# A change to a kernel

A Trainium2 kernel in raw Bass. Each change is traced through the code before it is run; then its result is given, and at the end why.

## The inputs

From the reference program:

~~~python
kernel_name = 'mk_prb_d1_jaxref_r8_3d9be5'
~~~

The reference program's inputs, by name, type and shape:

~~~text
L0_attn_x: float32 [16, 256, 128]
L0_attn_Wq: float32 [8, 8]
L0_attn_Wk: float32 [8, 8]
L0_attn_Wv: float32 [8, 8]
L0_ffn_gate_w: float32 [128, 16]
L0_ffn_gate_b: float32 [16]
L0_ffn_w1: float32 [16, 128, 176]
L0_ffn_b1: float32 [16, 176]
L0_ffn_w3: float32 [16, 128, 176]
L0_ffn_b3: float32 [16, 176]
L0_ffn_w2: float32 [16, 176, 128]
L0_ffn_b2: float32 [16, 128]
L0_ffn_sw1: float32 [128, 352]
L0_ffn_sb1: float32 [352]
L0_ffn_sw3: float32 [128, 352]
L0_ffn_sb3: float32 [352]
L0_ffn_sw2: float32 [352, 128]
L0_ffn_sb2: float32 [128]
~~~

## The kernel

This version passes the check below. Parts that the changes do not touch are left out, as marked.

~~~python
import concourse.bass as bass
from concourse import mybir
from contextlib import ExitStack
ALU = mybir.AluOpType
ACT = mybir.ActivationFunctionType
AX = mybir.AxisListType
F32 = mybir.dt.float32
F32R = mybir.dt.float32r
BF16 = mybir.dt.bfloat16
I32 = mybir.dt.int32
U32 = mybir.dt.uint32
P = 128
C, T = 16, 256
N = C * T
NT = N // P
GT = 4
NG = NT // GT
GW = GT * P
QT = 2 * GT
POOLED = (4, 5)
HT = NT // 2
H, D = 16, 8
NE, F = 16, 176
FH = F // 2
FP = 96
SP3 = 112
F2 = 2 * F
SF = 352
SCH = [(0, 128), (128, 128), (256, 96)]
NB = len(SCH)
NS = (2 * N + NE * (P - 1)) // P
UN = 12
HELD = 4
ROW = P + 16
TOK, CWT = P + 1, P + 2
RS = N // P + 1
ND = NS - 2 * N // P
NSL = NE * RS + ND
NZ = NE + ND
CL, NC = 2, NT // 2
YX = 8
DONE = (HT, HT + 8, HT + 12, HT + 14, NT)
LV = len(DONE) + 1
TAIL = tuple((c, 2) for c in range(0, C - 2, 2)) + ((C - 2, 1), (C - 1, 1))
LOOP_ADDS = (0, 1, 2, 3, 4)
TAIL_PE = 5
TAIL_DVE = (6, 7, 8)
ADD_AT = (58, 59, 61, 62, 64, 65, 67, 68, 70, 71, 73, 74, 76, 77, 79, 80, 81, 81, 82, 82)
COVER = tuple((2 * t * P + NE * (P - 1)) // P for t in DONE)
FETCH = {59: 0, 61: 1, 63: 2, 65: 3, 74: 4, 76: 5}
FINAL = {6: 3, 7: 4, 8: 5}
LOOPED = 60
NW = 11
KEPT = 4
RAW = 8
WP = P - 1
EARLY = ((2, 3), (5, 6))
EG = 7
G_BANK = (4, 7)
PACE_UP = {0: 4, 1: 5, 4: 6, 14: 8, 18: 9, 20: 10, 23: 11, 25: 12, 27: 13, 42: 16, 43: 17, 48: 18, 49: 19, 54: 20, 56: 21, 58: 22, 59: 23, 62: 24}
PACE_Y = {12: 1, 17: 2, 22: 3, 28: 4, 29: 5, 34: 6, 35: 7, 37: 8}
PACE_W = {21: 1, 24: 2, 26: 3, 31: 4, 40: 5, 44: 6, 50: 7, 53: 8, 57: 9, 60: 10}
PACE_Z = {10: 1, 16: 2, 39: 4, 46: 5, 52: 6}
EPS = 1e-5
BIG = 3.0e38
WQ = NE * F2 // NW
NBIAS = NE * F2
K_ID, K_BLK, K_U, K_ONE = 0, 128, 256, 384
K_REV = 512
K_SLOT = K_REV + NE
K_EOFF = K_SLOT + 1
K_TOK = K_EOFF + NE
K_TOK2 = K_TOK + NT
K_PAD = K_TOK2 + NT
K_FOLD = K_PAD + NZ
K_RND = K_FOLD + P
K_STEP = K_RND + LV * NE
K_GW = K_STEP + LV * NE
K_GB = K_GW + NE
K_SB = K_GB + NE
K_HL = K_SB + 2 * NB
K_FIN = K_HL + NE
K_FINB = K_FIN + UN
KW = K_FINB + UN
WARM = 9
NY = 2 * N + NZ * P
class Chain:
    def __init__(self, eng, sem):
        self.eng, self.sem, self.base, self.n = eng, sem, 0, 0
    def did(self, ins):
        ins.then_inc(self.sem, 1)
        self.n += 1
    def sync(self, ins=None):
        if ins is not None:
            self.did(ins)
        self.eng.wait_ge(self.sem, self.base + self.n)
    def turn(self, start, it, per):
        self.base, self.n = start + it * per, 0
    def after(self, total):
        self.base, self.n = 0, total
def build(nc, d):
    ctx = ExitStack()
    with ctx:
        def sb(name, shape, dt=F32):
            return ctx.enter_context(nc.sbuf_tensor(name, shape, dt))
        def sem(name):
            return ctx.enter_context(nc.semaphore(name))
        xslot = nc.dram_tensor("xslot", (NSL * P, ROW), F32).ap()
        ydram = nc.dram_tensor("ydram", (NY, P), F32).ap()
        vdram = nc.dram_tensor("vdram", (1, C * P), F32).ap()
        bdram = nc.dram_tensor("bdram", (2, NBIAS), F32).ap()
# ... lines 112 to 114 left out
        X = sb("X", [P, NT, P])
        XR = sb("XR", [P, NT, ROW])
# ... lines 117 to 133 left out
        fw = sb("fw", [P, NE * (F2 + 2 * P)])
        w13 = fw[:, 0:NE * F2]
        w2 = fw[0:FP, NE * F2:NE * (F2 + 2 * P)]
        braw = sb("braw", [P, NBIAS // P])
        bhi = sb("bhi", [P, NBIAS // P], F32R)
        blo = sb("blo", [P, NBIAS // P], F32R)
        w13h = sb("w13h", [P, NE * F2], F32R)
        w13l = sb("w13l", [P, NE * F2], F32R)
        rxh = sb("rxh", [P, 2, P], F32R)
        rxl = sb("rxl", [P, 2, P], F32R)
        sc = sb("sc", [P, NT * H])
        sd = sb("sd", [P, C, 2 * H])
        pr = sb("pr", [P, C, 2 * H])
        alt = sb("alt", [P, NT, 2])
        mbf = sb("mbf", [P, 2, NE, HT], BF16)
        cum = sb("cum", [P, 2, NE, HT], BF16)
        gate = sb("gate", [P, 8, NT * NE])
        lg, ex, lg2, m1, m2, eq = (gate[:, k].rearrange("p (t e) -> p t e", e=NE) for k in range(6))
        keep = gate[:, 7, 0:NE * HT].rearrange("p (e t) -> p e t", t=HT)
# ... lines 153 to 155 left out
        mxa = sb("mxa", [P, 2 * H])
# ... lines 157 to 161 left out
        emi = sb("emi", [2, NS], I32)
# ... lines 163 to 167 left out
        vS = sb("vS", [C, P])
        def landing(c, w):
            flat, n = (XR[:].rearrange("p t r -> p (t r)"), c) if c < YX else (xnT, c - YX)
            return flat[:, n * 2 * CL * P:(n + w) * 2 * CL * P].rearrange("p (t k e) -> p t k e", k=2, e=P)
        RX = fw[:, 0:UN * ROW].rearrange("p (u r) -> p u r", r=ROW)
        prod_w = prod[:].rearrange("p b w -> p (b w)")
        sg = prod_w[:, 2 * P:2 * P + 2 * F].rearrange("p (b w) -> p b w", b=2)
        ra = prod_w[:, 2 * P + 2 * F:2 * P + 4 * F].rearrange("p (b w) -> p b w", b=2)
        Wk = fw[:, UN * ROW:UN * ROW + (UN + 4) * P]
        yb = Wk[:, 0:UN * P].rearrange("p (u e) -> p u e", e=P)
        raT = Wk[0:FH + 1, UN * P:(UN + 4) * P].rearrange("p (b w) -> p b w", b=2)
        PS = ctx.enter_context(nc.psum_tensor("PS", [P, 8, 512], F32))
        MX, MX2, R1, R2, SUM, CW1, CW2 = range(7)
        ident = kc[:, K_ID:K_ID + P]
        rev_b = kc[:, K_REV:K_REV + NE].rearrange("p (a e) -> p a e", a=1).to_broadcast([P, HT, NE])
        def over_e(col):
            return col.rearrange("p (t a) -> p t a", a=1).to_broadcast([P, HT, NE])
# ... lines 185 to 195 left out
        s_at, s_ax = sem("s_at"), sem("s_ax")
        k_s1, k_r1 = (sem(n) for n in ("k_s1", "k_r1"))
        d_sc = [[[sem(f"d_sc{k}{h}{q}") for q in range(2)] for h in range(2)] for k in range(2)]
        d_rx = [sem(f"d_rx{u}") for u in range(UN)]
        d_y = [sem(f"d_y{u}") for u in range(UN)]
        r_tp, r_xh, r_xl, r_up, r_sg, r_a, r_at, r_att, r_dn, r_y = (
            sem(n) for n in ("r_tp", "r_xh", "r_xl", "r_up", "r_sg", "r_a", "r_at", "r_att", "r_dn", "r_y"))
# ... lines 203 to 207 left out
        s_w, s_wh, s_wl = sem("s_w"), sem("s_wh"), sem("s_wl")
        s_f1, s_f2 = sem("s_f1"), sem("s_f2")
        x_v = d["x"].rearrange("(c p b) e -> p c (b e)", p=P, b=CL)
        out_v = d["out"].rearrange("(c p b) e -> p c (b e)", p=P, b=CL)
        y_v = ydram[0:2 * N, :].rearrange("(p t k) e -> p t k e", t=NT, k=2)
        xs_v = xslot.rearrange("(s p) r -> s p r", p=P)
        def steps(run, between={}):
            for j in range(-1, NS + 4):
                if j in between:
                    between[j]()
                run(j)
        def has(j):
            return 0 <= j < NS
        block = ctx.enter_context(nc.Block(no_gpsimd_drain=True))
        @block.sync
        def _(sp):
            def load_x(g):
                sp.dma_start(X[:, g * GT:(g + 1) * GT, :].rearrange("p (c b) e -> p c (b e)", b=CL),
                             x_v[:, g * GT // CL:(g + 1) * GT // CL, :]).then_inc(l_x[g], 16)
# ... lines 227 to 240 left out
            sp.dma_start(w13, d["w13"]).then_inc(l_w13, 16)
            sp.dma_start(w2, d["w2"]).then_inc(l_w2, 16)
            sp.wait_ge(k_bl, 1)
            for k, part in enumerate((bhi, blo)):
# ... lines 245 to 249 left out
            for e in range(NE):
                sp.reg_load(pad, padr[0:1, e:e + 1])
                row = sp.snap(pad, min_val=e * RS * P, max_val=e * RS * P + N)
                sp.dma_start(xslot[bass.ds(row, P), :], fz_v[:, e, :]).then_inc(d_fill, 16)
            sp.wait_ge(d_vs, 16)
            sp.wait_ge(s_idx, 4)
            sp.wait_ge(s_cw, 4)
            sp.dma_start(Vb.rearrange("p c e -> p (c e)"), vdram.to_broadcast([P, C * P])).then_inc(d_vb, 16)
            sp.wait_ge(d_bst, 32)
            sp.wait_ge(d_fill, 16 + 16 * NE)
            sp.dma_start(w13h[WP:P, :].bitcast(F32), bdram[0:1, :]).then_inc(d_bup, 16)
            sp.wait_ge(s_sm, 2 * NB)
            sp.dma_start(w13l[WP:P, :].bitcast(F32), bdram[1:2, :]).then_inc(d_bup, 16)
            def scattered(h):
                for k in range(2):
                    for q in range(2):
                        sp.wait_ge(d_sc[k][h][q], 16 * QT)
            held = [sp.alloc_register(f"slot{v}") for v in range(HELD)]
            def load(j, u, used):
                at = slice(j, j + 1) if isinstance(j, int) else bass.ds(j, 1)
                sp.reg_load(held[u % HELD], emi[1:2, at])
                if used is not None:
                    sp.wait_ge(d_y[u], 16 * used)
                sl = sp.snap(held[u % HELD], min_val=0, max_val=NSL - 1)
                sp.dma_start(RX[:, u, :], xs_v[bass.ds(sl, 1)].rearrange("s p r -> p (s r)")).then_inc(d_rx[u], 16)
            sp.wait_ge(s_w, KEPT)
            sp.wait_ge(s_em, 1)
# ... lines 277 to 287 left out
            def fetch(i):
                c, w = TAIL[i]
                sp.dma_start(landing(c, w), y_v[:, c * CL:(c + w) * CL, :, :]).then_inc(d_yl[i], 16)
# ... lines 291 to 298 left out
            def landed(i):
                for j in range(NS - UN, COVER[FINAL[i] - 1]):
                    sp.wait_ge(d_y[j % UN], last[i][j])
            def store_added(i):
                c, w = TAIL[i]
                sp.wait_ge(s_l2, 2 * LOOP_ADDS.index(i) + 2)
                sp.dma_start(out_v[:, c:c + w, :],
                             X[:, c * CL:(c + w) * CL, :].rearrange("p (c b) e -> p c (b e)", b=CL)).then_inc(d_o, 16)
# ... lines 307 to 323 left out
        def _(pool):
            ch = Chain(pool, cp)
            def gate():
                pool.sem_inc(p_gate, 1)
            ch.sync(pool.memset(keep, 1.0))
            pool.memset(keep[:, :, 0:1], 0.0).then_inc(k_keep, 1)
            pool.memset(fz, 0.0).then_inc(k_fz, 1)
            pool.memset(XR[:, :, CWT + 1:ROW], 0.0)
            pool.memset(XR[:, :, P:P + 1], 1.0)
            pool.wait_ge(l_kc, 16)
            pool.tensor_copy(lbf[:], kc[:, K_U:K_U + P])
            pool.tensor_copy(eob[:], kc[0:2, K_HL:K_HL + NE])
            pool.tensor_copy(obf[:], kc[:, K_ONE:K_ONE + P]).then_inc(k_bf, 1)
            pool.wait_ge(k_fz, 1)
            pool.tensor_copy(fz.rearrange("p (s r) -> p s r", r=ROW)[:, :, TOK:TOK + 1].bitcast(I32),
                             kc[:, K_PAD:K_PAD + NZ].bitcast(I32).rearrange("p (s a) -> p s a", a=1)).then_inc(k_fz, 1)
            ch.did(pool.tensor_copy(XR[:, :, TOK:TOK + 1].bitcast(I32),
                                    kc[:, K_TOK:K_TOK + NT].bitcast(I32).rearrange("p (s a) -> p s a", a=1)))
            ch.did(pool.tensor_copy(alt[:, :, 0:1].bitcast(I32),
                                    kc[:, K_TOK2:K_TOK2 + NT].bitcast(I32).rearrange("p (s a) -> p s a", a=1)))
            pool.wait_ge(l_ws, 16)
            pool.tensor_tensor(wbd[:], wbd[:], kc[:, K_BLK:K_BLK + P].rearrange("p (a b) -> p a b", a=1)
                               .to_broadcast([P, 3, P]), ALU.mult).then_inc(k_wbd, 1)
            for g in POOLED:
                pool.wait_ge(s_rs, g // 2 + 1)
                for t in range(g * GT, (g + 1) * GT):
                    ins = pool.tensor_scalar(XR[:, t, 0:P], X[:, t, :], mv[:, t, 0:1], rstd[:, t:t + 1],
                                             ALU.subtract, ALU.mult)
                ins.then_inc(s_xp, 1)
            ch.sync()
            n = 0
            for h in range(2):
                for k in range(2):
                    pool.wait_ge(s_idx, 2 * h + k + 1)
                    pool.wait_ge(s_cw, 2 * h + k + 1)
                    for q in range(2):
                        part = slice(h * HT + q * QT, h * HT + (q + 1) * QT)
                        if k == 1:
                            pool.wait_ge(d_sc[0][h][q], 16 * QT)
                            ch.sync(pool.tensor_copy(XR[:, part, TOK:CWT + 1], alt[:, part, :]))
                        for t in range(part.start, part.stop):
                            if n in PACE_UP:
                                pool.wait_ge(s_up, PACE_UP[n])
                            if n in PACE_Y:
                                pool.wait_ge(s_y, PACE_Y[n])
                            if n in PACE_W:
                                pool.wait_ge(s_w, PACE_W[n])
                            if n in PACE_Z:
                                pool.wait_ge(s_z, PACE_Z[n])
                            pool.indirect_dma_start(xslot, bass.IndirectOffsetOnAxis(ap=idx[:, k, t:t + 1], axis=0),
                                                    XR[:, t, :], None).then_inc(d_sc[k][h][q], 16)
                            n += 1
            def run(j):
                if has(j - 3):
                    v = (j - 3) % UN
                    pool.wait_ge(r_y, j - 2)
                    gate()
                    pool.indirect_dma_start(ydram, bass.IndirectOffsetOnAxis(ap=RX[:, v, TOK:TOK + 1].bitcast(I32), axis=0),
                                            yb[:, v, :], None).then_inc(d_y[v], 16)
            steps(run)
        @block.vector
        def _(dve):
            ch = Chain(dve, cd)
            def stats(g):
                dve.wait_ge(l_x[g], 16)
                for t in range(g * GT, (g + 1) * GT):
                    ins = dve.bn_stats(st[:, t, :], X[:, t, :])
                ch.sync(ins)
                for t in range(g * GT, (g + 1) * GT):
                    ins = dve.bn_aggr(mv[:, t, :], st[:, t, :])
                ins.then_inc(s_var, 1)
            def invert(q):
                dve.wait_ge(s_std, q + 1)
                v = rstd[:, q * QT:(q + 1) * QT]
                dve.reciprocal(v, v).then_inc(s_rs, 1)
            def norm(g):
                dve.wait_ge(s_rs, g // 2 + 1)
                for t in range(g * GT, (g + 1) * GT):
                    ins = dve.tensor_scalar(XR[:, t, 0:P], X[:, t, :], mv[:, t, 0:1], rstd[:, t:t + 1],
                                            ALU.subtract, ALU.mult)
                ins.then_inc(s_xn, 1)
            def half(h):
                return slice(h * HT, (h + 1) * HT)
            def flat(v, h):
                return v[:, half(h)].rearrange("p t e -> p (t e)")
            def first(h):
                v = half(h)
                at = PS[:, G_BANK[h], 0:HT * NE].rearrange("p (t e) -> p t e", e=NE)
                dve.wait_ge(s_gl, (h + 1) * NG // 2)
                ch.sync(dve.tensor_reduce(sm[:, MX, v], at, AX.X, ALU.max))
                dve.tensor_tensor(lg[:, v], at, over_e(sm[:, MX, v]), ALU.subtract).then_inc(s_dl, 1)
                dve.wait_ge(s_dl, h + 1)
                ch.sync(dve.scalar_tensor_tensor(out=eq[:, v], in0=lg[:, v], scalar=0.0, in1=rev_b,
# ... lines 417 to 419 left out
                ch.sync(dve.scalar_tensor_tensor(out=flat(lg2, h), in0=flat(m1, h), scalar=-BIG, in1=flat(lg, h),
                                                 op0=ALU.mult, op1=ALU.add))
            def second(h):
                v = half(h)
                dve.tensor_reduce(sm[:, MX2, v], lg2[:, v], AX.X, ALU.max).then_inc(s_m2, 1)
                dve.wait_ge(s_m2, h + 1)
                ch.sync(dve.tensor_tensor(eq[:, v], lg2[:, v], over_e(sm[:, MX2, v]), ALU.is_equal))
                ch.sync(dve.tensor_tensor(eq[:, v], eq[:, v], rev_b, ALU.mult))
            def third(h):
                v = half(h)
                ch.sync(dve.tensor_reduce(sm[:, R2, v], eq[:, v], AX.X, ALU.max))
                ch.sync(dve.tensor_tensor(m2[:, v], over_e(sm[:, R2, v]), rev_b, ALU.is_equal))
                ch.sync(dve.tensor_tensor(mbf[:, h], m1[:, v].rearrange("p t e -> p e t"),
                                          m2[:, v].rearrange("p t e -> p e t"), ALU.add))
            def weigh(h):
                v = half(h)
                dve.wait_ge(s_exg, 2 * h + 2)
                ch.sync(dve.tensor_reduce(sm[:, SUM, v], ex[:, v], AX.X, ALU.add))
                dve.reciprocal(XR[:, v, CWT:CWT + 1], sm[:, SUM, v].rearrange("p (t a) -> p t a", a=1)).then_inc(s_cw, 1)
                dve.wait_ge(s_cw, 2 * h + 1)
                dve.tensor_tensor(alt[:, v, 1:2], sm[:, CW2, v].rearrange("p (t a) -> p t a", a=1),
                                  XR[:, v, CWT:CWT + 1], ALU.mult).then_inc(s_cw, 1)
            def rank(h):
                dve.wait_ge(k_keep, 1)
                dve.tensor_tensor_scan(cum[:, h].rearrange("p e t -> p (e t)"), keep.rearrange("p e t -> p (e t)"),
                                       mbf[:, h].rearrange("p e t -> p (e t)"), 0.0, ALU.mult, ALU.add).then_inc(s_cum, 1)
            def index(k, h):
                v = half(h)
# ... lines 448 to 484 left out
            def slot_table():
# ... lines 486 to 504 left out
                ch.sync(dve.tensor_scalar(slf[:, 0:1], slf[:, 0:1], float(NE - 1), None, ALU.min))
                dve.tensor_tensor(slf[:, 1:2], slf[:, 1:2], slot_no, ALU.add).then_inc(s_sl, 1)
            def final_waits():
                reach = se[0:1, 1, :].rearrange("p (k e) -> p k e", e=NE)[:, LV - len(FINAL):LV, NE - 1:NE].to_broadcast([1, len(FINAL), UN])
# ... lines 509 to 511 left out
                dve.scalar_tensor_tensor(out=fin[:].rearrange("p (k j) -> p k j", j=UN),
                                         in0=finf[:].rearrange("p (k j) -> p k j", j=UN), scalar=16.0, in1=base,
                                         op0=ALU.mult, op1=ALU.add).then_inc(s_fin, 1)
            def slots():
                dve.wait_ge(s_slt, 1)
                dve.tensor_copy(emi[:], PS[0:2, 4, LV * NE:LV * NE + NS]).then_inc(s_em, 1)
            def gated(g, b):
                for c, (_, m) in enumerate(SCH):
                    dve.wait_ge(s_si, g * NB + c + 1)
                    dve.tensor_tensor(sS[0:m, b, c, :], sS[0:m, b, c, :], sG[0:m, b, c, :], ALU.mult).then_inc(s_sm, 1)
            def gated_up(g, c):
                m, k, b = SCH[c][1], (c + g) % 2, g % 2
                dve.wait_ge(s_sg, g * NB + c + 2 * NB + 1)
                dve.scalar_tensor_tensor(out=sS[0:m, b, c, :], in0=PS[0:m, 2 + k, :], scalar=sbc[0:m, c, 1:2],
                                         in1=sS[0:m, b, c, :], op0=ALU.add, op1=ALU.mult).then_inc(s_sm, 1)
            def add_z(g):
                dve.wait_ge(s_z, g + 1)
                v = X[:, g * GT:(g + 1) * GT, :].rearrange("p t e -> p (t e)")
                dve.tensor_tensor(v, PS[:, 5 if g < 2 else 4, :], v, ALU.add).then_inc(s_za, 1)
            def attend(g, z_in):
                for k in range(2):
                    c = g * 2 + k
                    prv = PS[:, 6, c * 2 * H:(c + 1) * 2 * H].rearrange("p (b h) -> p b h", b=2).rearrange(
                        "p b (h a) -> p b h a", a=1).to_broadcast([P, 2, H, D])
                    vbv = Vb[:, c:c + 1, :].rearrange("p a (h e) -> p a h e", h=H).to_broadcast([P, 2, H, D])
                    ins = dve.tensor_tensor(PS[:, 7, k * 2 * P:(k + 1) * 2 * P].rearrange("p (b h e) -> p b h e", b=2, h=H),
                                            prv, vbv, ALU.mult)
                ins.then_inc(s_at, 1)
                dve.wait_ge(s_at, g + 1)
                if z_in:
                    dve.wait_ge(s_za, g + 1)
                v = X[:, g * GT:(g + 1) * GT, :].rearrange("p t e -> p (t e)")
                dve.tensor_tensor(v, PS[:, 7, :], v, ALU.add).then_inc(s_ax, 1)
                dve.wait_ge(s_ax, g + 1)
            def score(g):
                dve.wait_ge(s_y, g + 1)
                if g >= 2:
                    ch.sync()
                dve.tensor_tensor(prod[:, g % 2, :].rearrange("p (t e) -> p t e", t=GT),
                                  PS[:, 6 + g % 2, :].rearrange("p (t e) -> p t e", t=GT),
                                  XR[:, g * GT:(g + 1) * GT, 0:P], ALU.mult).then_inc(s_pr, 1)
            def tally(g):
                dve.wait_ge(s_pr, g + 1)
                ch.did(dve.tensor_reduce(sc[:, g * GT * H:(g + 1) * GT * H],
                                         prod[:, g % 2, :].rearrange("p (r d) -> p r d", d=D), AX.X, ALU.add))
            def split(q):
                dve.wait_ge(s_wh, q + 1)
                cols = slice(q * WQ, (q + 1) * WQ)
                dve.tensor_tensor(w13l[0:WP, cols], PS[0:WP, 5, 0:WQ], w13h[0:WP, cols].bitcast(F32), ALU.subtract).then_inc(s_wl, 1)
            def shift_scores():
                ch.sync()
                sc_v = sc[:].rearrange("p (c r) -> p c r", c=C)
                ch.sync(dve.tensor_reduce(mxa[:], sc_v.rearrange("p c r -> p r c"), AX.X, ALU.max))
                dve.tensor_tensor(sd[:], sc_v, mxa[:].rearrange("p (a r) -> p a r", a=1).to_broadcast([P, C, 2 * H]),
                                  ALU.subtract).then_inc(s_ds, 1)
            def shares():
                dve.wait_ge(s_exa, 1)
                ch.sync(dve.tensor_reduce(mxa[:], pr[:].rearrange("p c r -> p r c"), AX.X, ALU.add))
                ch.sync(dve.reciprocal(mxa[:], mxa[:]))
                ch.sync(dve.tensor_tensor(PS[:, 6, :].rearrange("p (c r) -> p c r", c=C), pr[:],
                                          mxa[:].rearrange("p (a r) -> p a r", a=1).to_broadcast([P, C, 2 * H]), ALU.mult))
                dve.wait_ge(d_vb, 16)
            gated(0, 0)
            first(1)
            add_z(0)
            second(1)
# ... lines 578 to 637 left out
            add_z(5)
            gated_up(7, 0)
            attend(5, True)
            gated_up(7, 1)
            split(9)
            dve.wait_ge(s_w, RAW)
            dve.memset(Wk[64:96, UN * P:(UN + 4) * P], 1.0).then_inc(k_r1, 1)
            gated_up(7, 2)
            attend(6, False)
            split(10)
            def run(j):
                if has(j + 1):
                    b = (j + 1) % 2
                    dve.wait_ge(r_xh, j + 2)
                    dve.tensor_tensor(rxl[:, b, :], PS[:, b, 0:P], rxh[:, b, :].bitcast(F32), ALU.subtract).then_inc(r_xl, 1)
                if has(j):
                    b = j % 2
                    dve.wait_ge(r_sg, j + 1)
                    dve.tensor_tensor(ra[:, b, :], sg[:, b, :], PS[:, 2 + b, F:F2], ALU.mult).then_inc(r_a, 1)
                if has(j - 2):
                    b, v = j % 2, (j - 2) % UN
                    dve.wait_ge(r_dn, j - 1)
                    dve.tensor_scalar(yb[:, v, :], PS[:, 6 + b, 0:P], RX[:, v, CWT:CWT + 1], None, ALU.mult).then_inc(r_y, 1)
            def dense_six():
                attend(7, False)
                add_z(6)
            def add_rows(n):
                i, b, k = LOOP_ADDS[n // 4], n // 2 % 2, n % 2
                c, w = TAIL[i]
                o = X[:, (c + b) * CL:(c + b + 1) * CL, :]
                rows = landing(c, w)[:, b * CL:(b + 1) * CL, k, :]
                if k:
                    dve.wait_ge(s_l1, n // 2 + 1)
                else:
                    dve.wait_ge(d_yl[i], 16)
                dve.tensor_tensor(o, rows, o, ALU.add).then_inc(s_l2 if k else s_l1, 1)
            for j in range(-1, NS + 4):
                if j == 0:
                    dense_six()
                if j == 1:
                    add_z(7)
                run(j)
                for n, at in enumerate(ADD_AT):
                    if at == j:
                        add_rows(n)
            for n, i in enumerate(TAIL_DVE):
                c, w = TAIL[i]
                o = X[:, c * CL:(c + w) * CL, :]
                dve.wait_ge(d_yl[i], 16)
                dve.tensor_tensor(o, landing(c, w)[:, :, 0, :], o, ALU.add).then_inc(s_f1, 1)
                dve.wait_ge(s_f1, n + 1)
                dve.tensor_tensor(o, o, landing(c, w)[:, :, 1, :], ALU.add).then_inc(s_f2, 1)
        @block.scalar
        def _(act):
            def early(n):
                g, c = n // NB, n % NB
                m = SCH[c][1]
                act.wait_ge(s_up, n + 1)
                act.activation(sS[0:m, g, c, :], PS[0:m, EARLY[n % 2][0], :], ACT.Identity, bias=sbc[0:m, c, 0:1]).then_inc(s_sg, 1)
                act.activation(sG[0:m, g, c, :], PS[0:m, EARLY[n % 2][1], :], ACT.Identity, bias=sbc[0:m, c, 1:2]).then_inc(s_sg, 1)
            def silus(g):
                for c, (_, m) in enumerate(SCH):
                    act.wait_ge(s_sg, 2 * (g * NB + c) + 2)
                    act.activation(sS[0:m, g, c, :], sS[0:m, g, c, :], ACT.Silu).then_inc(s_si, 1)
            def shifted_exp(h):
                act.wait_ge(s_dl, h + 1)
                v = slice(h * HT, (h + 1) * HT)
                act.activation(ex[:, v, :].rearrange("p t e -> p (t e)"), lg[:, v, :].rearrange("p t e -> p (t e)"), ACT.Exp).then_inc(s_exg, 1)
            def deviation(q):
                act.wait_ge(s_var, 2 * q + 2)
                act.activation(rstd[:, q * QT:(q + 1) * QT], mv[:, q * QT:(q + 1) * QT, 1], ACT.Sqrt,
                               bias=eps[:, 0:1]).then_inc(s_std, 1)
            def copies(g):
                act.wait_ge(s_tp, g + 1)
                for k in range(2):
                    act.activation(xnT[:, g * GW + k * T:g * GW + (k + 1) * T], PS[:, g % 2, k * T:(k + 1) * T],
                                   ACT.Copy, accum_out=xsum[:, 2 * g + k:2 * g + k + 1]).then_inc(s_xt, 1)
            def second_exp(h):
                act.wait_ge(s_m2, h + 1)
                act.activation(sm[:, CW2, h * HT:(h + 1) * HT], sm[:, MX2, h * HT:(h + 1) * HT], ACT.Exp).then_inc(s_exg, 1)
            def gates(g, c):
                m, b = SCH[c][1], g % 2
                k = (c + g) % 2
                act.wait_ge(s_up, g * NB + c + 1)
                act.activation(sS[0:m, b, c, :], PS[0:m, k, :], ACT.Silu, bias=sbc[0:m, c, 0:1]).then_inc(s_sg, 1)
            def high(q):
                act.wait_ge(s_w, q + 1)
                act.activation(w13h[0:WP, q * WQ:(q + 1) * WQ], PS[0:WP, 5, 0:WQ], ACT.Copy).then_inc(s_wh, 1)
            act.wait_ge(k_warm, 1)
            act.activation(eps[:, 1:2], eps[:, 0:1], ACT.Sqrt)
# ... lines 728 to 745 left out
            act.wait_ge(l_b, 16)
            act.activation(bhi[:], braw[:], ACT.Copy).then_inc(k_bh, 1)
            silus(0)
            copies(6)
            copies(7)
            early(5)
            act.wait_ge(k_mbd, 1)
            act.activation(mbd[:], PS[:, 0, 0:P], ACT.Copy).then_inc(k_mbd, 1)
            act.wait_ge(s_v, 1)
            act.activation(vS[:], PS[0:C, 1, 0:P], ACT.Copy).then_inc(s_vs, 1)
            silus(1)
            shifted_exp(1)
# ... lines 758 to 770 left out
            act.wait_ge(s_z, 3)
            gates(4, 0)
            gates(4, 1)
            gates(4, 2)
            high(4)
            act.wait_ge(s_ds, 1)
            act.activation(pr[:].rearrange("p c r -> p (c r)"), sd[:].rearrange("p c r -> p (c r)"), ACT.Exp,
                           scale=float(P) ** -0.5).then_inc(s_exa, 1)
            act.wait_ge(s_z, 4)
            gates(5, 0)
            gates(5, 1)
            high(5)
            gates(5, 2)
# ... lines 784 to 790 left out
            act.wait_ge(s_z, 6)
            gates(7, 0)
            gates(7, 1)
            high(9)
            gates(7, 2)
            high(10)
            def run(j):
                if has(j + 1):
                    b = (j + 1) % 2
                    act.wait_ge(r_tp, j + 2)
                    act.activation(rxh[:, b, :], PS[:, b, 0:P], ACT.Copy).then_inc(r_xh, 1)
                if has(j):
                    b = j % 2
                    act.wait_ge(r_up, j + 1)
                    act.activation(sg[:, b, :], PS[:, 2 + b, 0:F], ACT.Silu).then_inc(r_sg, 1)
                if has(j - 1):
                    b = (j - 1) % 2
                    act.wait_ge(r_at, j)
                    act.activation(raT[0:FH, b, :], PS[0:FH, 5 - b, 0:2 * P], ACT.Copy).then_inc(r_att, 1)
            act.wait_ge(k_r1, 1)
            steps(run)
            c, w = TAIL[TAIL_PE]
            act.wait_ge(r_f, 1)
            act.activation(X[:, c * CL:(c + w) * CL, :].rearrange("p t e -> p (t e)"), PS[:, 0, :], ACT.Copy).then_inc(r_fs, 1)
            act.wait_ge(r_fs, 1)
            act.dma_start(out_v[:, c:c + w, :],
# ... lines 817 to 822 left out
        def _(pe):
            def turn(g):
# ... lines 825 to 830 left out
                for t in range(GT):
                    ins = pe.transpose(PS[:, g % 2, t * P:(t + 1) * P], XR[:, g * GT + t, 0:P], ident)
                ins.then_inc(s_tp, 1)
            def bias(h):
                pe.matmul(PS[:, G_BANK[h], 0:HT * NE].rearrange("p (t e) -> p t e", e=NE), kc[0:1, K_ONE:K_ONE + P],
                          gb.rearrange("p (a e) -> p a e", a=1).to_broadcast([1, HT, NE]), start=True, stop=False)
            def logits(g):
                pe.wait_ge(s_xt, 2 * g + 2)
                for t in range(g * GT, (g + 1) * GT):
                    k = t % HT
                    ins = pe.matmul(PS[:, G_BANK[t // HT], k * NE:(k + 1) * NE], xnT[:, t * P:(t + 1) * P], gw, start=False, stop=(k == HT - 1))
                ins.then_inc(s_gl, 1)
            def rank(h):
                at = PS[:, 4, h * HT * NE:(h + 1) * HT * NE].rearrange("p (e t) -> p e t", e=NE)
# ... lines 845 to 848 left out
                if h:
                    pe.matmul(at, obf[:], cum[:, 0, :, HT - 1:HT].to_broadcast([P, NE, HT]), start=False, stop=False)
                pe.matmul(at, obf[:], cum[:, h], start=False, stop=True).then_inc(s_rk, 1)
            def project(g):
                if g >= 2:
                    pe.wait_ge(s_pr, g - 1)
                for t in range(GT):
                    tile = g * GT + t
                    ins = pe.matmul(PS[:, 6 + g % 2, t * P:(t + 1) * P], xnT[:, tile * P:(tile + 1) * P], mbd[:],
                                    start=True, stop=True)
                ins.then_inc(s_y, 1)
            def up(g, c):
                f, m = SCH[c]
                k = (c + g) % 2
                if g == 2 and c < 2:
                    pe.wait_ge(s_sg, 4 * NB - 2)
                else:
                    pe.wait_ge(s_sm, g * NB + c - 1)
                xv = xnT[:, g * GW:(g + 1) * GW]
                pe.matmul(PS[0:m, k, :], sw1[:, f:f + m], xv, start=True, stop=True)
                pe.matmul(PS[0:m, 2 + k, :], sw3[:, f:f + m], xv, start=True, stop=True).then_inc(s_up, 1)
            def fold(q):
                if q:
                    pe.wait_ge(s_wl, q)
                else:
                    pe.wait_ge(l_w13, 16)
                    pe.wait_ge(s_za, 2)
                pe.matmul(PS[:, 5, 0:WQ], kc[:, K_FOLD:K_FOLD + P], w13[:, q * WQ:(q + 1) * WQ],
                          start=True, stop=True).then_inc(s_w, 1)
            def early(n):
                f, m = SCH[n % NB]
                if n >= 2:
                    pe.wait_ge(s_sg, 2 * n - 2)
                xv = xnT[:, (n // NB) * GW:(n // NB + 1) * GW]
                pe.matmul(PS[0:m, EARLY[n % 2][0], :], sw1[:, f:f + m], xv, start=True, stop=True)
                pe.matmul(PS[0:m, EARLY[n % 2][1], :], sw3[:, f:f + m], xv, start=True, stop=True).then_inc(s_up, 1)
            def down(g):
                b = g % 2
                pe.wait_ge(s_sm, g * NB + NB)
                if g == 2:
                    pe.wait_ge(s_em, 1)
                elif g:
                    pe.wait_ge(s_za, g)
                for t in range(GT):
                    zt = PS[:, 5 if g < 2 else 4, t * P:(t + 1) * P]
                    for c, (_, m) in enumerate(SCH):
                        k = m + (c == NB - 1)
                        ins = pe.matmul(zt, sS[0:k, b, c, t * P:(t + 1) * P], sw2[0:k, c, :], start=(c == 0), stop=(c == NB - 1))
                ins.then_inc(s_z, 1)
# ... lines 898 to 948 left out
            for k in range(LV):
                at = PS[:, 4, k * NE:(k + 1) * NE]
                ins = pe.matmul(at, obf[:], cum[:, 0, :, HT - 1], start=True, stop=(k < 2))
                if k >= 2:
                    ins = pe.matmul(at, obf[:], cum[:, 1, :, DONE[k - 1] - HT - 1], start=False, stop=True)
            ins.then_inc(s_tot, 1)
            project(2)
            up(3, 1)
# ... lines 957 to 961 left out
            pe.wait_ge(s_sl, 1)
            pe.matmul(PS[0:2, 4, LV * NE:LV * NE + NS], slf[:], ident[0:NS, 0:NS], start=True, stop=True).then_inc(s_slt, 1)
            project(4)
            up(4, 1)
# ... lines 966 to 985 left out
            up(7, 0)
            up(7, 1)
            fold(9)
            up(7, 2)
            fold(10)
            pe.wait_ge(s_sm, NG * NB - 1)
            held = [pe.alloc_register(f"expert{v}") for v in range(HELD)]
            def read_expert(j, u):
                at = slice(j, j + 1) if isinstance(j, int) else bass.ds(j, 1)
                pe.reg_load(held[u % HELD], emi[0:1, at])
            def expert(u):
                return pe.snap(held[u % HELD], min_val=0, max_val=NE - 1)
            def run(j):
                if has(j + 1):
                    b, v = (j + 1) % 2, (j + 1) % UN
                    if j == 0:
                        pe.wait_ge(s_sm, NG * NB)
                    pe.wait_ge(d_rx[v], 16 * ((j + 1) // UN + 1))
                    pe.transpose(PS[:, b, 0:P], RX[:, v, 1:P + 1], ident).then_inc(r_tp, 1)
                if has(j):
                    b = j % 2
                    e = expert(j)
                    if j == 0:
                        pe.wait_ge(s_wl, NW)
                        pe.wait_ge(d_bup, 32)
                        pe.wait_ge(l_w2, 16)
                    pe.wait_ge(r_xl, j + 1)
                    for k, (x, w) in enumerate(((rxh, w13h), (rxl, w13h), (rxh, w13l))):
                        ins = pe.matmul(PS[:, 2 + b, 0:F2], x[:, b, :], w[:, bass.ds(e * F2, F2)], start=(k == 0), stop=(k == 2))
                    ins.then_inc(r_up, 1)
                    if has(j + 1):
                        read_expert(j + 1, j + 1)
                if has(j - 1):
                    b = (j - 1) % 2
                    pe.wait_ge(r_a, j)
                    if j == 2:
                        pe.wait_ge(s_za, NG)
                    pe.transpose(PS[0:FH, 5 - b, 0:P], ra[:, b, 0:FH], ident)
                    pe.transpose(PS[0:FH, 5 - b, P:2 * P], ra[:, b, FH:F], ident).then_inc(r_at, 1)
                if has(j - 2):
                    b = j % 2
                    e = expert(j - 2)
                    if j == 2:
                        pe.wait_ge(s_ax, NG)
                    pe.wait_ge(r_att, j - 1)
                    if not has(j - 1):
                        pe.wait_ge(r_y, j - 3)
                    for k in range(2):
                        n = FH + 1 - k
                        ins = pe.matmul(PS[:, 6 + b, 0:P], raT[0:n, b, k * P:(k + 1) * P],
                                        w2[0:n, bass.ds(e * 2 * P + k * P, P)], start=(k == 0), stop=(k == 1))
                    ins.then_inc(r_dn, 1)
            read_expert(0, 0)
            steps(run, {0: lambda: down(6), 1: lambda: down(7)})
            pe.wait_ge(r_xl, NS)
            c, w = TAIL[TAIL_PE]
            pe.wait_ge(d_yl[TAIL_PE], 16)
            at = PS[:, 0, :].rearrange("p (t e) -> p t e", e=P)
            pe.matmul(at, ident, X[:, c * CL:(c + w) * CL, :], start=True, stop=False)
            pe.matmul(at, ident, landing(c, w)[:, :, 0, :], start=False, stop=False)
            pe.matmul(at, ident, landing(c, w)[:, :, 1, :], start=False, stop=True).then_inc(r_f, 1)
def constants():
    import numpy as np
# ... lines 1049 to 1072 left out
def arrays_of(inp):
# ... lines 1074 to 1078 left out
    w2 = np.zeros((FP, NE, 2, P), np.float32)
# ... lines 1080 to 1084 left out
    for c, (at, m) in enumerate(SCH):
# ... lines 1086 to 1091 left out
    r = {
        "x": a["L0_attn_x"].reshape(N, P),
        "kc": kc,
        "wqk": np.concatenate([np.tile(a["L0_attn_Wq"], (H, H)), np.tile(a["L0_attn_Wk"], (H, H)),
                               np.tile(a["L0_attn_Wv"].T, (H, H))], axis=1),
# ... lines 1097 to 1102 left out
def program(nc, arrays):
    d = {n: nc.dram_tensor(f"in_{n}", v.shape, mybir.dt.from_np(v.dtype), kind="ExternalInput").ap()
         for n, v in arrays.items()}
    d["out"] = nc.dram_tensor("out_0", (N, P), F32, kind="ExternalOutput").ap()
    build(nc, d)
def kernel(**inputs):
    import concourse.bacc as bacc
    from concourse.bass_utils import run_bass_kernel_spmd
    arrays = arrays_of(inputs)
    nc = bacc.Bacc("TRN2", target_bir_lowering=False, num_devices=1)
    program(nc, arrays)
    r = run_bass_kernel_spmd(nc, [{f"in_{n}": v for n, v in arrays.items()}], core_ids=[0])
    return r.results[0]["out_0"].reshape(C, T, P)
~~~

## The check

Each version is built for the chip and then run in the instruction-level simulator with its race detector on. The run must end, and the outputs must be finite and agree with the reference within bounds. A version can fail by a data race, a semaphore race, a deadlock, NaN or inf, wrong values, a read of memory that it has not written, or a refusal by the build. The simulator fills memory that was never written with NaN and refuses most reads of bytes that still belong to an earlier tile.

## Change 1, to the kernel above

~~~diff
--- before.py
+++ after.py
@@ -31,6 +31,10 @@
 NS = (2 * N + NE * (P - 1)) // P
 UN = 12
 HELD = 4
+EHELD = 8
+NP = (NS + 1) // 2
+UP_BANK = ((0, 1), (3, 5))
+X_BANK, AT_BANK, DN_BANK = 2, (7, 4), 6
 ROW = P + 16
 TOK, CWT = P + 1, P + 2
 RS = N // P + 1
@@ -52,7 +56,7 @@
 LOOPED = 60
 NW = 11
 KEPT = 4
-RAW = 8
+RAW = 9
 WP = P - 1
 EARLY = ((2, 3), (5, 6))
 EG = 7
@@ -139,11 +143,11 @@
         blo = sb("blo", [P, NBIAS // P], F32R)
         w13h = sb("w13h", [P, NE * F2], F32R)
         w13l = sb("w13l", [P, NE * F2], F32R)
-        rxh = sb("rxh", [P, 2, P], F32R)
-        rxl = sb("rxl", [P, 2, P], F32R)
+        rxh = sb("rxh", [P, 4, P], F32R)
+        rxl = sb("rxl", [P, 4, P], F32R)
         sc = sb("sc", [P, NT * H])
         sd = sb("sd", [P, C, 2 * H])
-        pr = sb("pr", [P, C, 2 * H])
+        pr = sc[:].rearrange("p (c r) -> p c r", c=C)
         alt = sb("alt", [P, NT, 2])
         mbf = sb("mbf", [P, 2, NE, HT], BF16)
         cum = sb("cum", [P, 2, NE, HT], BF16)
@@ -171,11 +175,12 @@
             return flat[:, n * 2 * CL * P:(n + w) * 2 * CL * P].rearrange("p (t k e) -> p t k e", k=2, e=P)
         RX = fw[:, 0:UN * ROW].rearrange("p (u r) -> p u r", r=ROW)
         prod_w = prod[:].rearrange("p b w -> p (b w)")
-        sg = prod_w[:, 2 * P:2 * P + 2 * F].rearrange("p (b w) -> p b w", b=2)
-        ra = prod_w[:, 2 * P + 2 * F:2 * P + 4 * F].rearrange("p (b w) -> p b w", b=2)
-        Wk = fw[:, UN * ROW:UN * ROW + (UN + 4) * P]
+        sg = prod_w[:, 2 * P:2 * P + 4 * F].rearrange("p (b w) -> p b w", b=4)
+        Wk = fw[:, UN * ROW:UN * ROW + (UN + 8) * P]
         yb = Wk[:, 0:UN * P].rearrange("p (u e) -> p u e", e=P)
-        raT = Wk[0:FH + 1, UN * P:(UN + 4) * P].rearrange("p (b w) -> p b w", b=2)
+        raT = Wk[0:FH + 1, UN * P:(UN + 8) * P].rearrange("p (b w) -> p b w", b=2)
+        A_AT = UN * ROW + (UN + 8) * P
+        ra = fw[:, A_AT:A_AT + 4 * F].rearrange("p (b w) -> p b w", b=4)
         PS = ctx.enter_context(nc.psum_tensor("PS", [P, 8, 512], F32))
         MX, MX2, R1, R2, SUM, CW1, CW2 = range(7)
         ident = kc[:, K_ID:K_ID + P]
@@ -212,12 +217,17 @@
         y_v = ydram[0:2 * N, :].rearrange("(p t k) e -> p t k e", t=NT, k=2)
         xs_v = xslot.rearrange("(s p) r -> s p r", p=P)
         def steps(run, between={}):
-            for j in range(-1, NS + 4):
-                if j in between:
-                    between[j]()
-                run(j)
-        def has(j):
-            return 0 <= j < NS
+            for p in range(-1, NP + 2):
+                if p in between:
+                    between[p]()
+                run(p)
+        def has(p):
+            return 0 <= p < NP
+        def width(p):
+            return min(2, NS - 2 * p)
+        def ups(p, lo, hi):
+            first, second = UP_BANK[p % 2]
+            return PS[:, first:first + (width(p) - 1) * (second - first) + 1:second - first, lo:hi]
         block = ctx.enter_context(nc.Block(no_gpsimd_drain=True))
         @block.sync
         def _(sp):
@@ -373,14 +383,13 @@
                             pool.indirect_dma_start(xslot, bass.IndirectOffsetOnAxis(ap=idx[:, k, t:t + 1], axis=0),
                                                     XR[:, t, :], None).then_inc(d_sc[k][h][q], 16)
                             n += 1
-            def run(j):
-                if has(j - 3):
-                    v = (j - 3) % UN
-                    pool.wait_ge(r_y, j - 2)
+            for p in range(NP):
+                pool.wait_ge(r_y, p + 1)
+                for j in range(2 * p, 2 * p + width(p)):
+                    v = j % UN
                     gate()
                     pool.indirect_dma_start(ydram, bass.IndirectOffsetOnAxis(ap=RX[:, v, TOK:TOK + 1].bitcast(I32), axis=0),
                                             yb[:, v, :], None).then_inc(d_y[v], 16)
-            steps(run)
         @block.vector
         def _(dve):
             ch = Chain(dve, cd)
@@ -566,9 +575,9 @@
                                   ALU.subtract).then_inc(s_ds, 1)
             def shares():
                 dve.wait_ge(s_exa, 1)
-                ch.sync(dve.tensor_reduce(mxa[:], pr[:].rearrange("p c r -> p r c"), AX.X, ALU.add))
+                ch.sync(dve.tensor_reduce(mxa[:], pr.rearrange("p c r -> p r c"), AX.X, ALU.add))
                 ch.sync(dve.reciprocal(mxa[:], mxa[:]))
-                ch.sync(dve.tensor_tensor(PS[:, 6, :].rearrange("p (c r) -> p c r", c=C), pr[:],
+                ch.sync(dve.tensor_tensor(PS[:, 6, :].rearrange("p (c r) -> p c r", c=C), pr,
                                           mxa[:].rearrange("p (a r) -> p a r", a=1).to_broadcast([P, C, 2 * H]), ALU.mult))
                 dve.wait_ge(d_vb, 16)
             gated(0, 0)
@@ -641,23 +650,25 @@
             gated_up(7, 1)
             split(9)
             dve.wait_ge(s_w, RAW)
-            dve.memset(Wk[64:96, UN * P:(UN + 4) * P], 1.0).then_inc(k_r1, 1)
+            dve.memset(Wk[64:96, UN * P:(UN + 8) * P], 1.0).then_inc(k_r1, 1)
             gated_up(7, 2)
             attend(6, False)
             split(10)
-            def run(j):
-                if has(j + 1):
-                    b = (j + 1) % 2
-                    dve.wait_ge(r_xh, j + 2)
-                    dve.tensor_tensor(rxl[:, b, :], PS[:, b, 0:P], rxh[:, b, :].bitcast(F32), ALU.subtract).then_inc(r_xl, 1)
-                if has(j):
-                    b = j % 2
-                    dve.wait_ge(r_sg, j + 1)
-                    dve.tensor_tensor(ra[:, b, :], sg[:, b, :], PS[:, 2 + b, F:F2], ALU.mult).then_inc(r_a, 1)
-                if has(j - 2):
-                    b, v = j % 2, (j - 2) % UN
-                    dve.wait_ge(r_dn, j - 1)
-                    dve.tensor_scalar(yb[:, v, :], PS[:, 6 + b, 0:P], RX[:, v, CWT:CWT + 1], None, ALU.mult).then_inc(r_y, 1)
+            def run(p):
+                if has(p + 1):
+                    q, w = 2 * ((p + 1) % 2), width(p + 1)
+                    dve.wait_ge(r_xh, p + 2)
+                    dve.tensor_tensor(rxl[:, q:q + w, :].rearrange("p b e -> p (b e)"), PS[:, X_BANK, q * P:(q + w) * P],
+                                      rxh[:, q:q + w, :].rearrange("p b e -> p (b e)").bitcast(F32), ALU.subtract).then_inc(r_xl, 1)
+                if has(p):
+                    q, w = 2 * (p % 2), width(p)
+                    dve.wait_ge(r_sg, p + 1)
+                    dve.tensor_tensor(ra[:, q:q + w, :], sg[:, q:q + w, :], ups(p, F, F2), ALU.mult).then_inc(r_a, 1)
+                if has(p - 2):
+                    q, w, v = 2 * (p % 2), width(p - 2), 2 * (p - 2) % UN
+                    dve.wait_ge(r_dn, p - 1)
+                    dve.tensor_tensor(yb[:, v:v + w, :], PS[:, DN_BANK, q * P:(q + w) * P].rearrange("p (b e) -> p b e", e=P),
+                                      RX[:, v:v + w, CWT:CWT + 1].to_broadcast([P, w, P]), ALU.mult).then_inc(r_y, 1)
             def dense_six():
                 attend(7, False)
                 add_z(6)
@@ -671,14 +682,14 @@
                 else:
                     dve.wait_ge(d_yl[i], 16)
                 dve.tensor_tensor(o, rows, o, ALU.add).then_inc(s_l2 if k else s_l1, 1)
-            for j in range(-1, NS + 4):
-                if j == 0:
+            for p in range(-1, NP + 2):
+                if p == 0:
                     dense_six()
-                if j == 1:
+                if p == 1:
                     add_z(7)
-                run(j)
+                run(p)
                 for n, at in enumerate(ADD_AT):
-                    if at == j:
+                    if at // 2 == p:
                         add_rows(n)
             for n, i in enumerate(TAIL_DVE):
                 c, w = TAIL[i]
@@ -774,7 +785,7 @@
             gates(4, 2)
             high(4)
             act.wait_ge(s_ds, 1)
-            act.activation(pr[:].rearrange("p c r -> p (c r)"), sd[:].rearrange("p c r -> p (c r)"), ACT.Exp,
+            act.activation(pr.rearrange("p c r -> p (c r)"), sd[:].rearrange("p c r -> p (c r)"), ACT.Exp,
                            scale=float(P) ** -0.5).then_inc(s_exa, 1)
             act.wait_ge(s_z, 4)
             gates(5, 0)
@@ -794,19 +805,20 @@
             high(9)
             gates(7, 2)
             high(10)
-            def run(j):
-                if has(j + 1):
-                    b = (j + 1) % 2
-                    act.wait_ge(r_tp, j + 2)
-                    act.activation(rxh[:, b, :], PS[:, b, 0:P], ACT.Copy).then_inc(r_xh, 1)
-                if has(j):
-                    b = j % 2
-                    act.wait_ge(r_up, j + 1)
-                    act.activation(sg[:, b, :], PS[:, 2 + b, 0:F], ACT.Silu).then_inc(r_sg, 1)
-                if has(j - 1):
-                    b = (j - 1) % 2
-                    act.wait_ge(r_at, j)
-                    act.activation(raT[0:FH, b, :], PS[0:FH, 5 - b, 0:2 * P], ACT.Copy).then_inc(r_att, 1)
+            def run(p):
+                if has(p + 1):
+                    q, w = 2 * ((p + 1) % 2), width(p + 1)
+                    act.wait_ge(r_tp, p + 2)
+                    act.activation(rxh[:, q:q + w, :].rearrange("p b e -> p (b e)"), PS[:, X_BANK, q * P:(q + w) * P],
+                                   ACT.Copy).then_inc(r_xh, 1)
+                if has(p):
+                    q, w = 2 * (p % 2), width(p)
+                    act.wait_ge(r_up, p + 1)
+                    act.activation(sg[:, q:q + w, :], ups(p, 0, F), ACT.Silu).then_inc(r_sg, 1)
+                if has(p - 1):
+                    b, w = (p - 1) % 2, width(p - 1)
+                    act.wait_ge(r_at, p)
+                    act.activation(raT[0:FH, b, 0:2 * w * P], PS[0:FH, AT_BANK[b], 0:2 * w * P], ACT.Copy).then_inc(r_att, 1)
             act.wait_ge(k_r1, 1)
             steps(run)
             c, w = TAIL[TAIL_PE]
@@ -989,55 +1001,64 @@
             up(7, 2)
             fold(10)
             pe.wait_ge(s_sm, NG * NB - 1)
-            held = [pe.alloc_register(f"expert{v}") for v in range(HELD)]
-            def read_expert(j, u):
-                at = slice(j, j + 1) if isinstance(j, int) else bass.ds(j, 1)
-                pe.reg_load(held[u % HELD], emi[0:1, at])
-            def expert(u):
-                return pe.snap(held[u % HELD], min_val=0, max_val=NE - 1)
-            def run(j):
-                if has(j + 1):
-                    b, v = (j + 1) % 2, (j + 1) % UN
-                    if j == 0:
+            held = [pe.alloc_register(f"expert{v}") for v in range(EHELD)]
+            def read_expert(j):
+                pe.reg_load(held[j % EHELD], emi[0:1, j:j + 1])
+            def expert(j):
+                return pe.snap(held[j % EHELD], min_val=0, max_val=NE - 1)
+            def run(p):
+                if has(p + 1):
+                    q = 2 * ((p + 1) % 2)
+                    for i in range(width(p + 1)):
+                        j = 2 * (p + 1) + i
+                        pe.wait_ge(d_rx[j % UN], 16 * (j // UN + 1))
+                        ins = pe.transpose(PS[:, X_BANK, (q + i) * P:(q + i + 1) * P], RX[:, j % UN, 1:P + 1], ident)
+                    ins.then_inc(r_tp, 1)
+                if has(p):
+                    q = 2 * (p % 2)
+                    if p == 0:
                         pe.wait_ge(s_sm, NG * NB)
-                    pe.wait_ge(d_rx[v], 16 * ((j + 1) // UN + 1))
-                    pe.transpose(PS[:, b, 0:P], RX[:, v, 1:P + 1], ident).then_inc(r_tp, 1)
-                if has(j):
-                    b = j % 2
-                    e = expert(j)
-                    if j == 0:
                         pe.wait_ge(s_wl, NW)
                         pe.wait_ge(d_bup, 32)
                         pe.wait_ge(l_w2, 16)
-                    pe.wait_ge(r_xl, j + 1)
-                    for k, (x, w) in enumerate(((rxh, w13h), (rxl, w13h), (rxh, w13l))):
-                        ins = pe.matmul(PS[:, 2 + b, 0:F2], x[:, b, :], w[:, bass.ds(e * F2, F2)], start=(k == 0), stop=(k == 2))
+                    pe.wait_ge(r_xl, p + 1)
+                    for i in range(width(p)):
+                        e = expert(2 * p + i)
+                        for k, (x, w) in enumerate(((rxh, w13h), (rxl, w13h), (rxh, w13l))):
+                            ins = pe.matmul(PS[:, UP_BANK[p % 2][i], 0:F2], x[:, q + i, :], w[:, bass.ds(e * F2, F2)],
+                                            start=(k == 0), stop=(k == 2))
                     ins.then_inc(r_up, 1)
-                    if has(j + 1):
-                        read_expert(j + 1, j + 1)
-                if has(j - 1):
-                    b = (j - 1) % 2
-                    pe.wait_ge(r_a, j)
-                    if j == 2:
+                    if has(p + 1):
+                        for i in range(width(p + 1)):
+                            read_expert(2 * (p + 1) + i)
+                if has(p - 1):
+                    q, b = 2 * ((p - 1) % 2), (p - 1) % 2
+                    pe.wait_ge(r_a, p)
+                    if p == 1:
+                        pe.wait_ge(s_ax, NG)
+                    if p == 2:
                         pe.wait_ge(s_za, NG)
-                    pe.transpose(PS[0:FH, 5 - b, 0:P], ra[:, b, 0:FH], ident)
-                    pe.transpose(PS[0:FH, 5 - b, P:2 * P], ra[:, b, FH:F], ident).then_inc(r_at, 1)
-                if has(j - 2):
-                    b = j % 2
-                    e = expert(j - 2)
-                    if j == 2:
-                        pe.wait_ge(s_ax, NG)
-                    pe.wait_ge(r_att, j - 1)
-                    if not has(j - 1):
-                        pe.wait_ge(r_y, j - 3)
-                    for k in range(2):
-                        n = FH + 1 - k
-                        ins = pe.matmul(PS[:, 6 + b, 0:P], raT[0:n, b, k * P:(k + 1) * P],
-                                        w2[0:n, bass.ds(e * 2 * P + k * P, P)], start=(k == 0), stop=(k == 1))
+                    for i in range(width(p - 1)):
+                        for k in range(2):
+                            ins = pe.transpose(PS[0:FH, AT_BANK[b], (2 * i + k) * P:(2 * i + k + 1) * P],
+                                               ra[:, q + i, k * FH:(k + 1) * FH], ident)
+                    ins.then_inc(r_at, 1)
+                if has(p - 2):
+                    q, b = 2 * (p % 2), p % 2
+                    pe.wait_ge(r_att, p - 1)
+                    if not has(p - 1):
+                        pe.wait_ge(r_y, p - 3)
+                    for i in range(width(p - 2)):
+                        e = expert(2 * (p - 2) + i)
+                        for k in range(2):
+                            n = FH + 1 - k
+                            ins = pe.matmul(PS[:, DN_BANK, (q + i) * P:(q + i + 1) * P], raT[0:n, b, (2 * i + k) * P:(2 * i + k + 1) * P],
+                                            w2[0:n, bass.ds(e * 2 * P + k * P, P)], start=(k == 0), stop=(k == 1))
                     ins.then_inc(r_dn, 1)
-            read_expert(0, 0)
+            for j in range(width(0)):
+                read_expert(j)
             steps(run, {0: lambda: down(6), 1: lambda: down(7)})
-            pe.wait_ge(r_xl, NS)
+            pe.wait_ge(r_a, NP)
             c, w = TAIL[TAIL_PE]
             pe.wait_ge(d_yl[TAIL_PE], 16)
             at = PS[:, 0, :].rearrange("p (t e) -> p t e", e=P)
~~~

### Trace

1. The diff, hunk by hunk.
- Constants: `EHELD = 8`, `NP`, `UP_BANK` (0,1)/(3,5), `X_BANK` 2, `AT_BANK` (7,4), `DN_BANK` 6; `RAW` goes from 8 to 9.
- `rxh`, `rxl` grow to four slots; `pr` becomes a view of `sc`.
- `sg` grows to four slots in `prod`; `Wk`/`raT` grow; `ra` moves into `fw` at `A_AT`.
- `steps`, `has`, `width`, `ups`: loops run over pairs.
- Pool: one `r_y` wait per pair, then one or two scatters.
- Vector: `pr` without `[:]`, a longer memset, pair-wide `run`, `ADD_AT` mapped by `at // 2`.
- Scalar: pair-wide copies and Silu.
- Tensor: eight registers, pair-wide transposes and matmuls, moved `s_sm`/`s_ax`/`s_za` waits, final `r_a` wait.

2. Trip counts. NS = (8192 + 2032)//128 = 79, so NP = 40 and `width(39)` = 1. Loops run p = -1..41. The last down projection is pair 39 at p = 41, and the last `r_y` is 40, as Pool's last wait needs. `ups` gives banks 0,1 on even p, `3:6:2` on odd p, and `3:4:2` at p = 39. Shapes agree.

3. Does the new `fw` layout overwrite live weights? RX ends at 12*144 = 1728, `Wk` at 1728 + 2560 = 4288, and `ra` at 4288 + 704 = 4992, all below `w13`'s end 5632. WQ = 512, so `RAW = 9` covers folds through column 4608, beyond the memset's 4288. `ra` needs ten folds; its first write follows `split(10)`, whose `dve.wait_ge(s_wh, q + 1)` implies eleven. `sg` ends at 256 + 704 = 960, where the old `ra` ended. This closes.

4. `pr` over `sc`: 16*32 = 512 columns, equal to NT*H. The Exp waits `s_ds`, which follows both reads of `sc`, and `shares` waits `s_exa`. It closes. The two larger buffers add 2048 bytes per partition and `pr` returns 2048; there is no growth.

5. Registers: pair p+1 is read at run(p) and last used at run(p+3). Its eight-slot successor, pair p+5, is loaded at run(p+4). No value is lost. `emi` is covered by `s_em` in `down(2)`.

6. First trips on reused banks. Before the loop Tensor waits `s_sm` for 23, so `gated_up(7, 1)`, reader of bank 2, is done before pair 0's transposes. At p = 0 the 24th `s_sm` and `s_wl` 11 free banks 0, 1, 3 and 5. At p = 1 `s_ax` 8 frees banks 7 and 6; at p = 2 `s_za` 8 frees bank 4. No wait went missing with the moved block.

7. Same-slot reuse, middle trip p = 10. Pair 11's transposes reuse pair 9's half of bank 2; run(9) waited `r_xl` 10, after both readers. Up of pair 10 reuses pair 8's banks, with `r_a` 9 waited in run(9). `AT_BANK` for pair 9 reuses pair 7's, with `r_att` 8 waited in run(9). Down of pair 8 reuses pair 6's half; `r_a` 10 comes from Vector's run(9), after pair 6's `r_y` in run(8). `rxh`, `sg`, `ra` and `raT` follow the same chain. Byte for byte, every reuse is ordered.

8. Now the other half of bank 2. Old transposes used `PS[:, b, 0:P]`, two banks alternately. Now both parities are in `X_BANK`. At p = -1 Tensor writes columns 0:256 and raises `r_tp` to 1. Scalar then reads them into `rxh`, and Vector reads them for `rxl`. Does anything hold pair 1's transposes until those reads end? Tensor's next work is `down(6)`, which waits `s_sm` 21 and `s_za` 6, then run(0), which waits only `d_rx[2]` and `d_rx[3]` and writes columns 256:512 of bank 2. `pe.wait_ge(r_xl, p + 1)` stands after these transposes. Neither `s_za` 6 nor `d_rx` implies `r_xh` 1. So a Tensor write and a Scalar read of one bank, on the same partitions, are unordered.

9. Does a middle trip close it by pipeline distance? Pair 10 is transposed in run(9); after that run(9) waits `r_xl` 10 (pair 9), `r_a` 9 (pair 8) and `r_att` 8 (pair 7). None implies Scalar's `r_xh` 11 or Vector's `r_xl` 11. Run(10) opens with pair 11's transposes into the same bank. The gap recurs on every trip.

10. Is disjointness of columns enough? The Trainium skill's page on PSUM says two different engines on one bank and 32-partition quadrant at once raise a collision even at disjoint columns, and asks for guarding by bank and quadrant. The quadrants coincide here: Tensor writes 128 partitions and Scalar reads 128. This is a bank conflict that nothing orders.

11. Bank 6 has the same shape. In run(10) Tensor waits `r_a` 10 and `r_att` 9, then writes pair 8's half. Vector's run(9) raises `r_a` to 10 before it handles pair 7's `yb`, which reads the other half of bank 6. `r_y` 8 is waited only in the tail branch, and there `r_y, p - 3` guards the same half only: at p = 41 it is 38, pair 37, while pair 38 may still be read.

12. has_written: the accumulating groups of both halves run one after another, so a start in the same bank clears no open group. Values are safe apart from the collisions.

13. Remaining places. `yb`: `2 * (p - 2) % UN` is even, so pairs stay inside twelve slots; reuse follows `d_y` through the RX load to `d_rx`. Pool still raises the gate once per item. `ADD_AT` 58..82 maps to p = 29..41, so all twenty adds run. The first needs fetch 0 (FETCH 59, COVER 47); by p = 29 rows through item 55 are produced, so no cycle shows. The final bank 0 use waits `r_a` 40, later than pair 38's read of banks 0 and 1. The new multiply takes one PSUM input and one broadcast SBUF input, a legal pairing. Some Sync lines with fetch waits are left out.

14. Weighing. Layout, registers, byte-level reuse and termination close. What stays open is one PSUM bank shared by Tensor writes and Scalar or Vector reads of the other half, first in bank 2 at pair 1's transposes, then in bank 6. The lack of an ordering line is certain; the overlap in time depends on the schedule, and a detector looking only at bytes would accept it. The forecast is a race reported as a PSUM bank conflict, first on `X_BANK`.

Verdict before the run: it fails with a data race (chance of passing: 36 in 100).

### Result

The version failed with a data race.

~~~text
PsumBankConflict: PSUM bank conflict (core 0): PE WRITE(PS) and the earlier Activation READ(PS) both use PSUM bank 2, partitions 0-31, and nothing orders them: the earlier instruction is Activation instruction #77 and engine PE is only synchronized with Activation instructions through #74.
Prior Instruction I-2461 : ACT Activation wait:S[r_tp]>=1 out=[dt.float32r@rxh_set:[[512, 128], [1, 256]]] in=[dt.float32@PS_set+1024:[[4096, 128], [1, 256]], 0, 1, 0] func=ActivationFunctionType.Copy  update:S[r_xh]++1
Current Instruction I-3078 :  PE Matmult wait:S[d_rx2]>=16 out=[dt.float32@PS_set+1280:[[4096, 128], [1, 128]]] in=[dt.float32@kc_set:[[1038, 128], [1, 128]], dt.float32@fw_set+289:[[9728, 128], [1, 128]]] start_tensor_calc=True stop_tensor_calc=True is_transpose=True tile_size=(128, 128) tile_position=(0, 0) 
~~~

## Trying a fix

Step 8 found it: I-3078, pair 1's transpose at PS+1280, is unordered with Activation #77's read at PS+1024; PE is synchronized through #74. The repair must supply `r_xl` before transposes and the preceding pair's `r_y` before bank 6 writes.

~~~diff
--- before.py
+++ after.py
@@ -1010,4 +1010,6 @@
                 if has(p + 1):
                     q = 2 * ((p + 1) % 2)
+                    if has(p):
+                        pe.wait_ge(r_xl, p + 1)
                     for i in range(width(p + 1)):
                         j = 2 * (p + 1) + i
@@ -1047,6 +1049,6 @@
                     q, b = 2 * (p % 2), p % 2
                     pe.wait_ge(r_att, p - 1)
-                    if not has(p - 1):
-                        pe.wait_ge(r_y, p - 3)
+                    if has(p - 3):
+                        pe.wait_ge(r_y, p - 2)
                     for i in range(width(p - 2)):
                         e = expert(2 * (p - 2) + i)
~~~

`r_xl` p+1 follows both readers of pair p's half of bank 2; `r_y` p-2 follows Vector's read of pair p-3 in bank 6. Neither awaited increment needs the blocked Tensor instruction, so no cycle appears. At p = 41 the count is 39, one below the total. The remaining risk is a hidden fault in left-out lines or in the two-bank views over banks 3 and 5; passing is likelier. Chance of passing: 82 in 100.

The patched version passed the check.

The run confirms the two waits together: pair p+1's transposes follow the reads of pair p, and bank 6 writes follow Vector's read of the preceding pair. Neither hunk was run alone, and the patched version was not run on a chip. It cures the fault, giving up the overlap between the halves of banks 2 and 6. The later `r_xl` wait now matters only at p = 39.

## Why change 1 failed

The rule that decides is the one on the Trainium skill's PSUM page: order two engines by bank and quadrant, because disjoint columns still collide. Before the change, `PS[:, b, 0:P]` and `PS[:, 6 + b, 0:P]` put consecutive items in different banks, so a wait for the item two back was enough. On a chip, accesses that overlap in time raise an error, and the reads return wrong data.

The trace in hindsight. Step 8 decided it, with the rule from step 10: the wait that would order the accesses stood after the transposes. Step 9 rightly refused pipeline distance as a substitute.

Step 11's conflict in bank 6 is a second one, not that of I-3078; it stands in the code, but its failure was not run, because the check stopped at bank 2. The patched version waits there for `r_y` p-2 whenever a pair p-3 exists, in place of the tail wait that reached one pair too few. Step 13's look at the fetches leans on Sync lines that are left out; the verdict does not.

To carry over. When a change packs buffers into one PSUM bank, check that any two accesses by different engines to the same bank and quadrant are ordered, in either direction and reads against reads included, even where their columns are disjoint, because the skill page's collision rule is per bank and quadrant, not per byte.
